# A change to a kernel

A Trainium2 kernel in raw Bass. Each change is traced through the code before it is run; then its result is given, and at the end why.

## The inputs

From the reference program:

~~~python
kernel_name = 'mk_xattn_ffn_d2_seqx_r4_5eabf1'
~~~

The reference program's inputs, by name, type and shape:

~~~text
x: float32 [16, 256, 256]
ctx_1024: float32 [16, 256, 256]
mask_1x1xSxS2_if1: int32 [1, 1, 256, 256]
L0_xattn_Wq: float32 [256, 256]
L0_xattn_bq: float32 [256]
L0_xattn_Wk: float32 [256, 256]
L0_xattn_bk: float32 [256]
L0_xattn_Wv: float32 [256, 256]
L0_xattn_bv: float32 [256]
L0_xattn_Wo: float32 [256, 256]
L0_xattn_bo: float32 [256]
L0_ffn_router_w: float32 [256, 16]
L0_ffn_router_b: float32 [16]
L0_ffn_gate_up_proj: float32 [16, 256, 512]
L0_ffn_gate_up_bias: float32 [16, 512]
L0_ffn_down_proj: float32 [16, 256, 256]
L0_ffn_down_bias: float32 [16, 256]
L1_xattn_Wq: float32 [256, 256]
L1_xattn_bq: float32 [256]
L1_xattn_Wk: float32 [256, 256]
L1_xattn_bk: float32 [256]
L1_xattn_Wv: float32 [256, 256]
L1_xattn_bv: float32 [256]
L1_xattn_Wo: float32 [256, 256]
L1_xattn_bo: float32 [256]
L1_ffn_w_gate: int32 [768, 256]
L1_ffn_w_up: int32 [768, 256]
L1_ffn_w_down: int32 [256, 768]
~~~

## The kernel

This version passes the check below. Parts that the changes do not touch are left out, as marked.

~~~python
from contextlib import ExitStack
import numpy as np
import concourse.bass as bass
from concourse import mybir
ALU = mybir.AluOpType
ACT = mybir.ActivationFunctionType
F32 = mybir.dt.float32
F32R = mybir.dt.float32r
F16 = mybir.dt.float16
BF16 = mybir.dt.bfloat16
I32 = mybir.dt.int32
U32 = mybir.dt.uint32
AX_X = mybir.AxisListType.X
P = 128
D = 256
KC = D // P
TOKENS = 4096
H = 16
E = 16
DH = D // H
UNIT = 256
UNITS = TOKENS // UNIT
QT = UNIT // P
EPS = 1e-5
MSTEP = 32768.0
# ... lines 26 to 31 stand in the diff
        @block.gpsimd
# ... lines 33 to 43 stand in the diff
        ps_s = ctx.enter_context(nc.psum_tensor(f"{tag}_ps_s", [P, 2, QT, UNIT], F32))
        ps_t = ctx.enter_context(nc.psum_tensor(f"{tag}_ps_t", [P, 2, QT, UNIT], F32))
        ps_o = ctx.enter_context(nc.psum_tensor(f"{tag}_ps_o", [P, 2, 2, UNIT], F32))
        ps_a = ctx.enter_context(nc.psum_tensor(f"{tag}_ps_a", [P, 2, UNIT], F32))
        ps_b = ctx.enter_context(nc.psum_tensor(f"{tag}_ps_b", [P, 2, UNIT], F32))
        w_raw = sb("w_raw", [P, 4, D])
        wq = sb("wq", [P, 2, KC, D], F32R)
        wk = sb("wk", [P, 2, KC, D], F32R)
        wv = sb("wv", [P, 2, KC, D], F32R)
        wo = sb("wo", [P, 2, 4, D], F32R)
        bq = sb("bq", [P, 2])
        bk = sb("bk", [P, 2])
        bv = sb("bv", [P, D])
# ... lines 57 to 64 stand in the diff
        cin = sb("cin", [P, 2, KC, UNIT])
        chi = sb("chi", [P, 2, KC, UNIT], F32R)
        clo = sb("clo", [P, 2, KC, UNIT], F32R)
        qs = sb("qs", [P, 2, 8, UNIT], F16)
        ks = sb("ks", [P, 2, 8, UNIT], F16)
        v1 = sb("v1", [P, 2, QT, H, 32])
        stats = sb("stats", [P, QT, 6])
        mv = sb("mv", [P, QT, 2])
        rstd = sb("rstd", [P, QT])
        xn = sb("xn", [P, QT, D])
        xhi = sb("xhi", [P, KC, UNIT], F32R)
        xlo = sb("xlo", [P, KC, UNIT], F32R)
# ... lines 77 to 85 stand in the diff
        yout = sb("yout", [P, 2, QT, D])
        w_loaded = sem("w_loaded")
# ... lines 88 to 93 stand in the diff
            @block.sync
            def _(sp):
                sp.dma_start(bq[:], w["bq"]).then_inc(const_loaded, 16)
# ... lines 97 to 104 stand in the diff
                    sp.dma_start(w_raw[:, 0:4 if name == "wo" else 2, :], w[name]).then_inc(w_loaded, 16)
            @block.gpsimd
            def _(pool):
                nc.gpsimd.memset(ident[:], 0.0).then_inc(gp, 1)
                nc.gpsimd.memset(ident16[:], 0.0).then_inc(gp, 1)
                nc.gpsimd.memset(v1[:], 1.0).then_inc(gp, 1)
                nc.gpsimd.memset(half[:], -0.5).then_inc(gp, 1)
                pool.wait_ge(gp, 4)
                for m in (ident, ident16):
                    nc.gpsimd.affine_select(out=m[:], in_=m[:], compare_op=ALU.not_equal, fill=1.0, base=0,
                                            pattern=[[-1, P]], channel_multiplier=1).then_inc(gp, 1)
# ... lines 116 to 122 stand in the diff
                    dve.wait_ge(w_loaded, 16 * (n + 1))
                    if name == "wq":
                        nc.vector.tensor_scalar(w_raw[:, 0:c], w_raw[:, 0:c], DH ** -0.5, None, ALU.mult).then_inc(const_ready, 1)
                        done += 1
                        dve.wait_ge(const_ready, done)
                    nc.vector.tensor_copy(dst[:, 0], w_raw[:, 0:c]).then_inc(const_ready, 1)
# ... lines 129 to 137 stand in the diff
        xn_done = sem("xn_done"); xt_done = sem("xt_done"); xhi_done = sem("xhi_done"); xlo_done = sem("xlo_done")
        chi_done = sem("chi_done"); clo_done = sem("clo_done"); xbo_done = sem("xbo_done")
        q_done = sem("q_done"); k_done = sem("k_done"); v_done = sem("v_done")
        qh_done = sem("qh_done"); ql_done = sem("ql_done"); kh_done = sem("kh_done"); kl_done = sem("kl_done")
        v1_done = sem("v1_done"); qs_stacked = sem("qs_stacked"); ks_stacked = sem("ks_stacked")
        s_done = sem("s_done"); max_done = sem("max_done"); mtr_done = sem("mtr_done"); mh_done = sem("mh_done")
# ... lines 144 to 156 stand in the diff
            step(-2, 0, False, False, True)
            step(-1, 1, False, True, True)
            with eng.Fori(0, UNITS // 2 - 1) as r:
# ... lines 160 to 163 left out
        def start(eng, sems):
            for s in sems:
                eng.sem_inc(s, CREDIT)
        with nc.Block() as block:
            @block.sync
            def _(sp):
                def load(u, b):
                    sp.wait_ge(xn_done, c1 + 2 * (u - 1))
                    sp.wait_ge(xbo_done, c1 + u - 1)
                    for q, view in enumerate(x_in(u)):
                        sp.dma_start(xin[:, b, q], view).then_inc(x_loaded[b], 16)
                    sp.wait_ge(clo_done, c1 + u - 1)
                    sp.sem_inc(apart, 1)
                    sp.dma_start(cin[:, b], ctx_t(u)).then_inc(ctx_loaded[b], 16)
                def step(u, b, t, s, p):
                    if not s and not t:
                        load(0, 0)
                        load(1, 1)
                    if s:
# ... lines 183 to 189 stand in the diff
                            sp.wait_ge(st_done, c1 + 16 * u + 16)
                            sp.sem_inc(apart, 1)
                        for dst, stacked, hi, lo, hi_done, lo_done, order in (
                                (qs, qs_stacked, 0, 1, qh_done, ql_done, (0, 2, 1)),
                                (ks, ks_stacked, 2, 3, kh_done, kl_done, (0, 1, 2))):
                            parts = (hi, lo, hi) if dst is qs else (hi, hi, lo)
                            sp.wait_ge(hi_done, c1 + u + 3)
                            for n in order:
                                if parts[n] == lo:
                                    sp.wait_ge(lo_done, c1 + u + 3)
                                for par in range(2):
                                    row = 64 * par + 16 * n
# ... lines 202 to 221 left out
                for b in range(2):
                    sp.wait_ge(stored[b], 16 + 32 * (UNITS // 2))
            @block.gpsimd
# ... lines 225 to 231 stand in the diff
                    pool.wait_ge(xn_done, c1 + 2 * n)
                    pool.sem_inc(apart, 1)
# ... lines 234 to 239 stand in the diff
                    nc.gpsimd.tensor_copy(chi[:, b], cin[:, b]).then_inc(chi_done, 1)
                    pool.wait_ge(chi_done, c1 + n + 1)
                    nc.gpsimd.tensor_tensor(clo[:, b], cin[:, b], chi[:, b].bitcast(F32), ALU.subtract).then_inc(clo_done, 1)
                    pool.wait_ge(x_loaded[b], (n - b) * 16 + 32)
                    pool.wait_ge(y_done, c1 + n - 1)
# ... lines 245 to 250 stand in the diff
                start(act, counters["act"])
# ... lines 252 to 370 stand in the diff
                                                           bv[:].rearrange("p (h d) -> p h d", d=DH), ALU.add)
                        last.then_inc(v1_done, 1)
                    if t:
                        dve.wait_ge(wo_done, c1 + u + 1)
                        dve.wait_ge(xbo_done, c1 + u + 1)
# ... lines 376 to 380 left out
                        nc.vector.tensor_tensor(yout[:, b], ps_b[:], xbo[:, b], ALU.add).then_inc(y_done, 1)
                run_units(dve, step)
            @block.tensor
            def _(pe):
                start(pe, counters["pe"])
                def three(out, pairs):
                    ops = [(x, y) for ah, al, bh, bl in pairs for x, y in ((ah, bh), (ah, bl), (al, bh))]
                    for i, (x, y) in enumerate(ops):
                        last = nc.tensor.matmul(out, x, y, start=i == 0, stop=i == len(ops) - 1)
# ... lines 390 to 459 stand in the diff
                        last.then_inc(v_done, 1)
# ... lines 461 to 472 stand in the diff
def routed_experts(nc, x_in, x_out, w):
    T = TOKENS // P
    C = 4
    CH = T // C
    K = 4
# ... lines 478 to 482 left out
    with ExitStack() as ctx:
        def sb(name, shape, dt=F32):
            return ctx.enter_context(nc.sbuf_tensor(f"ex_{name}", shape, dt))
        def sem(name):
            return ctx.enter_context(nc.semaphore(f"ex_{name}"))
# ... lines 488 to 495 left out
        ident = sb("ident", [P, P]); ident16 = sb("ident16", [P, P], F16)
        apart = sem("apart")
        with ExitStack() as rctx:
            def rt(name, shape, dt=F32):
                return rctx.enter_context(nc.sbuf_tensor(f"rt_{name}", shape, dt))
            def rsem(name):
                return rctx.enter_context(nc.semaphore(f"rt_{name}"))
# ... lines 503 to 505 left out
            ps_t = rctx.enter_context(nc.psum_tensor("rt_ps_t", [P, 512], F32))
# ... lines 507 to 512 left out
            xin = rt("xin", [P, 2, C, D]); xn = rt("xn", [P, 2, C, D]); xh = rt("xh", [P, 2, C, 2, D], F16)
# ... lines 514 to 520 left out
            stats_done = rsem("stats_done"); mv_done = rsem("mv_done"); var_done = rsem("var_done"); rstd_done = rsem("rstd_done")
            xn_done = rsem("xn_done"); hi_done = rsem("hi_done"); lo_done = rsem("lo_done")
            xt_done = rsem("xt_done"); xt_copied = rsem("xt_copied"); lg_done = rsem("lg_done"); lg_added = rsem("lg_added")
# ... lines 524 to 530 left out
            with nc.Block() as block:
# ... lines 532 to 652 left out
                def _(pe):
# ... lines 654 to 667 left out
                    for s in (xt_done, lg_done):
                        pe.sem_inc(s, CREDIT)
                    chunks(pe, step)
            ex = rt("ex", [P, T, K]); total = rt("total", [P, T])
# ... lines 672 to 678 stand in the diff
            step_done = rsem("step_done"); ex_done = rsem("ex_done"); took_done = rsem("took_done"); rank_done = rsem("rank_done")
            lanes_done = rsem("lanes_done"); groups_done = rsem("groups_done"); added = rsem("added"); inverted = rsem("inverted")
            with nc.Block() as block:
                @block.vector
                def _(dve):
                    n = 0
                    def then(ins):
                        nonlocal n
                        n += 1
                        ins.then_inc(step_done, 1)
                        dve.wait_ge(step_done, n)
                    nc.vector.tensor_tensor(ex[:], best[:, :, 0:K], best[:, :, 0:1].to_broadcast([P, T, K]), ALU.subtract).then_inc(ex_done, 1)
# ... lines 691 to 707 left out
                    then(nc.vector.reduce_sum(tiles[:], over[:], axis=AX_X))
                    then(nc.vector.tensor_tensor_scan(end[:], one_e[:], tiles[:], 0.0, ALU.mult, ALU.add))
                    then(nc.vector.tensor_tensor(first[:], end[:], tiles[:], ALU.subtract))
                    then(nc.vector.tensor_scalar(first[:], first[:], float(R), None, ALU.mult))
                    then(nc.vector.tensor_tensor(rank[:], upto[:].rearrange("p e t -> p t e"), sums[:], ALU.subtract))
                    then(nc.vector.tensor_tensor(rank[:], rank[:], ps_r[:, 1].rearrange("p (t e) -> p t e", e=E), ALU.add))
                    then(nc.vector.tensor_tensor(rank[:], rank[:], first[:].unsqueeze(1).to_broadcast([P, T, E]), ALU.add))
# ... lines 715 to 728 stand in the diff
                            dve.wait_ge(added, t - 3)
                        nc.vector.tensor_tensor(at_lane[:, s], lanef[:, t].unsqueeze(2).to_broadcast([P, K, P]),
                                                row_iota[:].unsqueeze(1).to_broadcast([P, K, P]), ALU.is_equal).then_inc(lanes_done, 1)
                        for k in range(K):
                            nc.vector.tensor_scalar(at_group[:, s, k], half_iota[:], groupf[:, t, k:k + 1], token_id[:, t:t + 1],
                                                    ALU.is_equal, ALU.mult).then_inc(groups_done, 1)
                    then(nc.vector.tensor_tensor(past[:], end[0:1].unsqueeze(1).to_broadcast([1, TILES, E]),
# ... lines 736 to 759 left out
        with ExitStack() as cctx:
            def cb(name, shape, dt=F32):
                return cctx.enter_context(nc.sbuf_tensor(f"cp_{name}", shape, dt))
            def csem(name):
                return cctx.enter_context(nc.semaphore(f"cp_{name}"))
# ... lines 765 to 768 left out
            rows = cb("rows", [P, 2, 2, 2 * D], F16)
# ... lines 770 to 776 left out
            y_done = csem("y_done"); y_copied = csem("y_copied")
# ... lines 778 to 790 left out
            def at(i, each=1):
# ... lines 792 to 903 left out
        with ExitStack() as mctx:
            def mb(name, shape, dt=F32):
                return mctx.enter_context(nc.sbuf_tensor(f"cb_{name}", shape, dt))
            def msem(name):
                return mctx.enter_context(nc.semaphore(f"cb_{name}"))
            ps_s = mctx.enter_context(nc.psum_tensor("cb_ps_s", [P, 2, 512], F32))
# ... lines 910 to 998 left out
def gated_ffn(nc, x_in, x_out, w):
    U = 512
    UN = TOKENS // U
    QT = U // P
    HC = 768 // P
    S = float(np.float32(1.0 / 127.0))
    with ExitStack() as ctx:
        def sb(name, shape, dt=F32):
            return ctx.enter_context(nc.sbuf_tensor(f"ff_{name}", shape, dt))
        def sem(name):
            return ctx.enter_context(nc.semaphore(f"ff_{name}"))
# ... lines 1010 to 1017 left out
        ident = sb("ident", [P, P]); half = sb("half", [P, QT])
        xin = sb("xin", [P, 2, QT, D])
        xres = sb("xres", [P, 2, QT, D])
        stats = sb("stats", [P, QT, 6]); mv = sb("mv", [P, QT, 2]); rstd = sb("rstd", [P, QT])
        xn = sb("xn", [P, QT, D])
        xhi = sb("xhi", [P, KC, U], F32R); xlo = sb("xlo", [P, KC, U], F32R)
# ... lines 1024 to 1061 left out
        c1 = CREDIT
        x_loaded = [sem("x_loaded0"), sem("x_loaded1")]
        res_loaded = [sem("res_loaded0"), sem("res_loaded1")]
        stats_done = sem("stats_done"); mv_done = sem("mv_done"); rs1 = sem("rs1"); rstd_done = sem("rstd_done")
        xn_done = sem("xn_done"); xt_done = sem("xt_done"); xhi_done = sem("xhi_done"); xlo_done = sem("xlo_done")
# ... lines 1067 to 1086 left out
        with nc.Block() as block:
# ... lines 1088 to 1200 left out
            def _(pe):
                start(pe, counters["pe"])
                def step(u, b, n, g, d):
                    for j in range(HC):
# ... lines 1205 to 1214 left out
                        if d and j < 4:
# ... lines 1216 to 1218 left out
                            toks = slice(j * P, j * P + P)
# ... lines 1220 to 1232 left out
def build(nc, ins, out, only=None):
    x = ins["x"]
    scratch = lambda name: nc.dram_tensor(name, [TOKENS, D], F32, kind="Internal").ap()
    x1 = out if only == "L0" else scratch("x1")
    x2 = out if only == "MOE" else scratch("x2")
    x3 = out if only == "L1" else scratch("x3")
    def natural(a):
        return lambda u: [a[bass.ds(u * UNIT + q * P, P), :] for q in range(2)]
    def wide(a):
        return lambda u: a[bass.ds(u * 512, 512), :].rearrange("(q p) d -> p q d", p=P)
    def by_position(a):
        v = a.rearrange("(b n) d -> n b d", b=16)
        return lambda u: [v[bass.ds(u * 16 + 8 * q, 8)] for q in range(2)]
    def weights(layer):
        w = {n: ins[f"{layer}_{n}"] for n in ("wq", "wk", "wv", "wo", "bq", "bk", "bv", "bo")}
        for n in ("wq", "wk", "wv", "wo"):
            w[n] = w[n].rearrange("(c p) n -> p c n", p=P)
        return w
    def tiles(a):
        return a.rearrange("(q p) k -> p q k", p=P)
# ... lines 1253 to 1263 stand in the diff
def layout(i):
    a = {"x": i["x"].reshape(TOKENS, D)}
    ctx = i["ctx_1024"]
    a["ctxT0"] = ctx.transpose(2, 0, 1).reshape(D, TOKENS)
# ... lines 1268 to 1275 stand in the diff
            a[f"{layer}_b{n}"] = i[f"{layer}_xattn_b{n}"][_ORDER].reshape(2, P).T
        a[f"{layer}_wv"] = i[f"{layer}_xattn_Wv"].T
        wo = np.zeros((H, 2, DH, D), np.float32)
        wo[:, 0] = i[f"{layer}_xattn_Wo"].T.reshape(H, DH, D)
        a[f"{layer}_wo"] = wo.reshape(2 * D, D)
# ... lines 1281 to 1293 left out
def kernel(**inputs):
# ... lines 1295 to 1298 left out
    ins = {k[3:]: nc.dram_tensor(k, v.shape, mybir.dt.from_np(v.dtype), kind="ExternalInput").ap() for k, v in arrays.items()}
# ... lines 1300 to 1303 left out
~~~

## The check

Each version is built for the chip and then run in the instruction-level simulator with its race detector on. The run must end, and the outputs must be finite and agree with the reference within bounds. A version can fail by a data race, a semaphore race, a deadlock, NaN or inf, wrong values, a read of memory that it has not written, or a refusal by the build. The simulator fills memory that was never written with NaN and refuses most reads of bytes that still belong to an earlier tile.

## Change 1, to the kernel above

~~~diff
--- before.py
+++ after.py
@@ -26,6 +26,7 @@
 MASKED = 65280.0 * MSTEP
 SLOT_ROWS = 256
 TILES = 80
+LAG = 3
 CREDIT = 16
 def clear(nc, sems):
     with nc.Block() as block:
@@ -33,11 +34,14 @@
         def _(pool):
             for s in sems:
                 pool.sem_clear(s)
-def attention(nc, tag, x_in, x_out, ctx_t, w, mask_q, mask_k):
+def attention(nc, tag, x_in, x_out, ctx_t, w, masks, kinds):
     with ExitStack() as ctx:
         def sb(name, shape, dt=F32):
             return ctx.enter_context(nc.sbuf_tensor(f"{tag}_{name}", shape, dt))
         sems = []
+        span = P if kinds else UNIT
+        rows_s = 48 + (8 if kinds else 0)
+        rows_t = rows_s + 2
         def sem(name):
             sems.append(ctx.enter_context(nc.semaphore(f"{tag}_{name}")))
             return sems[-1]
@@ -57,8 +61,9 @@
         bo = sb("bo", [P, D])
         ident = sb("ident", [P, P])
         ident16 = sb("ident16", [P, P], BF16)
-        mraw = sb("mraw", [P, 2, QT, UNIT], I32)
-        mbias = sb("mbias", [P, 2, QT, UNIT], BF16)
+        if masks:
+            mraw = sb("mraw", [P, 2, QT, UNIT], I32)
+            mbias = sb("mbias", [P, 2, QT, UNIT], BF16)
         half = sb("half", [P, QT])
         xin = sb("xin", [P, 2, QT, D])
         xbo = sb("xbo", [P, 2, QT, D])
@@ -77,9 +82,9 @@
         nat = sb("nat", [P, 4, 2, UNIT], F16)
         mx = sb("mx", [P, QT, H])
         mt = sb("mt", [H, 2, UNIT], F16)
-        pt = sb("pt", [P, 4, QT, UNIT])
-        rec = sb("rec", [P, 2, UNIT])
-        recs = sb("recs", [P, 2, UNIT])
+        pt = sb("pt", [P, 8, QT, span])
+        rec = sb("rec", [P, UNIT])
+        recs = sb("recs", [P, UNIT])
         an = sb("an", [P, 2, UNIT])
         ahi = sb("ahi", [P, 4, UNIT], F32R)
         alo = sb("alo", [P, 4, UNIT], F32R)
@@ -88,6 +93,8 @@
         w_used = sem("w_used")
         const_loaded = sem("const_loaded")
         const_ready = sem("const_ready")
+        ks_set = sem("ks_set")
+        kinds_loaded = sem("kinds_loaded")
         gp = sem("gp_setup")
         apart = sem("apart")
         with nc.Block() as block:
@@ -97,8 +104,14 @@
                 sp.dma_start(bk[:], w["bk"]).then_inc(const_loaded, 16)
                 sp.dma_start(bv[:], w["bv"].partition_broadcast(P)).then_inc(const_loaded, 16)
                 sp.dma_start(bo[:], w["bo"].partition_broadcast(P)).then_inc(const_loaded, 16)
-                sp.dma_start(mraw[:, 0], mask_q).then_inc(const_loaded, 16)
-                sp.dma_start(mraw[:, 1], mask_k).then_inc(const_loaded, 16)
+                for i in range(2):
+                    if masks:
+                        sp.dma_start(mraw[:, i], masks[i]).then_inc(const_loaded, 16)
+                if kinds:
+                    sp.wait_ge(ks_set, 2)
+                    for par in range(2):
+                        for dst, rows in zip((qs, ks), kinds):
+                            sp.dma_start(dst[64 * par + 48:64 * par + 56].rearrange("p b j t -> p (b j t)"), rows).then_inc(kinds_loaded, 16)
                 for n, name in enumerate(("wq", "wk", "wv", "wo")):
                     if n:
                         sp.wait_ge(w_used, n)
@@ -116,7 +129,7 @@
             @block.vector
             def _(dve):
                 for top in (32, 96):
-                    nc.vector.memset(ks[top:top + 32], -MSTEP)
+                    nc.vector.memset(ks[top:top + 32], -MSTEP).then_inc(ks_set, 1)
                 done = 0
                 for n, (name, dst) in enumerate((("wq", wq), ("wk", wk), ("wv", wv), ("wo", wo))):
                     c = 4 if name == "wo" else 2
@@ -129,9 +142,12 @@
                     done += 1
                     dve.wait_ge(const_ready, done)
                     nc.vector.tensor_tensor(dst[:, 1], w_raw[:, 0:c], dst[:, 0].bitcast(F32), ALU.subtract).then_inc(w_used, 1)
-                dve.wait_ge(const_loaded, 96)
+                dve.wait_ge(const_loaded, 96 if masks else 64)
+                if kinds:
+                    dve.wait_ge(kinds_loaded, 64)
                 nc.vector.tensor_scalar(bq[:], bq[:], DH ** -0.5, None, ALU.mult)
-                nc.vector.tensor_scalar(mbias[:], mraw[:], 0.0, -MASKED, ALU.is_equal, ALU.mult)
+                if masks:
+                    nc.vector.tensor_scalar(mbias[:], mraw[:], 0.0, -MASKED, ALU.is_equal, ALU.mult)
         c1 = CREDIT
         x_loaded = [sem("x_loaded0"), sem("x_loaded1")]; ctx_loaded = [sem("ctx_loaded0"), sem("ctx_loaded1")]
         stats_done = sem("stats_done"); mv_done = sem("mv_done"); rs1 = sem("rs1"); rstd_done = sem("rstd_done")
@@ -144,13 +160,13 @@
         ml_done = sem("ml_done"); m_stacked = sem("m_stacked")
         st_done = sem("st_done"); exp_done = sem("exp_done"); pv_done = sem("pv_done")
         rec_done = sem("rec_done"); recs_done = sem("recs_done"); an_done = sem("an_done")
-        ahi_done = sem("ahi_done"); alo_done = sem("alo_done"); wo_done = sem("wo_done"); y_done = sem("y_done")
+        ahi_done = sem("ahi_done"); alo_done = sem("alo_done"); alo3_done = sem("alo3_done"); wo_done = sem("wo_done"); y_done = sem("y_done")
         stored = [sem("stored0"), sem("stored1")]
         counters = {
             "act": [xhi_done, qh_done, kh_done, mh_done, exp_done, ahi_done],
-            "dve": [stats_done, mv_done, xn_done, xlo_done, ql_done, kl_done, v1_done, max_done, ml_done,
-                    rec_done, recs_done, an_done, alo_done, y_done],
-            "pool": [rs1, rstd_done, chi_done, clo_done, xbo_done],
+            "dve": [stats_done, mv_done, xlo_done, ql_done, kl_done, v1_done, max_done, ml_done,
+                    rec_done, recs_done, an_done, alo3_done, y_done],
+            "pool": [rs1, rstd_done, xn_done, chi_done, clo_done, xbo_done, alo_done],
             "pe": [xt_done, q_done, k_done, v_done, s_done, mtr_done, st_done, pv_done, wo_done],
         }
         def run_units(eng, step):
@@ -183,7 +199,7 @@
                         for i, done in ((0, mh_done), (1, ml_done)):
                             sp.wait_ge(done, c1 + u + 2)
                             for par in range(2):
-                                row = 64 * par + 48 + i
+                                row = 64 * par + rows_s + i
                                 sp.dma_start(qs[row:row + 1, 1 - b], mt[8 * par:8 * par + 8, i, :]).then_inc(m_stacked, 16)
                     if p:
                         if t:
@@ -225,7 +241,12 @@
             def _(pool):
                 start(pool, counters["pool"])
                 def step(u, b, t, s, p):
+                    def part_low(g):
+                        pool.wait_ge(ahi_done, c1 + 4 * u + g + 1)
+                        nc.gpsimd.tensor_tensor(alo[:, g], an[:, g % 2], ahi[:, g].bitcast(F32), ALU.subtract).then_inc(alo_done, 1)
                     if not p:
+                        for g in range(3 if t else 0):
+                            part_low(g)
                         return
                     n = u + 2
                     pool.wait_ge(mv_done, c1 + 2 * n + 2)
@@ -234,6 +255,12 @@
                     nc.gpsimd.tensor_scalar(rstd[:], mv[:, :, 1], EPS, None, ALU.add).then_inc(rs1, 1)
                     pool.wait_ge(rs1, c1 + n + 1)
                     nc.gpsimd.tensor_tensor(rstd[:], rstd[:], half[:], ALU.pow).then_inc(rstd_done, 1)
+                    pool.wait_ge(rstd_done, c1 + n + 1)
+                    pool.wait_ge(xt_done, c1 + n)
+                    pool.sem_inc(apart, 1)
+                    for q in range(QT):
+                        nc.gpsimd.tensor_scalar(xn[:, q], xin[:, b, q], mv[:, q, 0:1], rstd[:, q:q + 1],
+                                                ALU.subtract, ALU.mult).then_inc(xn_done, 1)
                     pool.wait_ge(ctx_loaded[b], (n - b) * 8 + 16)
                     pool.wait_ge(v_done, c1 + n - 1)
                     pool.sem_inc(apart, 1)
@@ -245,6 +272,8 @@
                     for q in range(QT):
                         last = nc.gpsimd.tensor_tensor(xbo[:, b, q], xin[:, b, q], bo[:], ALU.add)
                     last.then_inc(xbo_done, 1)
+                    for g in range(3 if t else 0):
+                        part_low(g)
                 run_units(pool, step)
             @block.scalar
             def _(act):
@@ -252,119 +281,111 @@
                 def step(u, b, t, s, p):
                     def exps(h):
                         act.wait_ge(st_done, c1 + 16 * u + h + 1)
-                        act.wait_ge(pv_done, c1 + 16 * u + h - 3)
-                        nc.scalar.activation(pt[:, h % 4], ps_t[:, h % 2], ACT.Exp).then_inc(exp_done, 1)
+                        act.wait_ge(pv_done, c1 + 4 * u + h // 4 - 1)
+                        nc.scalar.activation(pt[:, h % 8], ps_t[:, h % 2, :, 0:span], ACT.Exp).then_inc(exp_done, 1)
                     def part_high(g):
-                        act.wait_ge(an_done, c1 + 2 * u + g + 1)
+                        act.wait_ge(an_done, c1 + 4 * u + g + 1)
                         act.wait_ge(wo_done, c1 + u)
-                        nc.scalar.copy(ahi[:, 2 * g:2 * g + 2], an[:]).then_inc(ahi_done, 1)
-                    for h in range(H):
-                        if t:
-                            exps(h)
-                        if h == 9 and p:
+                        nc.scalar.copy(ahi[:, g], an[:, g % 2]).then_inc(ahi_done, 1)
+                    def project_high(part, done, ps, bias, high_done):
+                        if s or t:
+                            act.wait_ge(qs_stacked, 96 * (u + 2))
+                            act.wait_ge(ks_stacked, 96 * (u + 2))
+                        act.wait_ge(done, c1 + u + 3)
+                        for m in range(2):
+                            last = nc.scalar.activation(nat[:, part, m], ps[:, m], ACT.Identity, bias=bias[:, m:m + 1])
+                        last.then_inc(high_done, 1)
+                    for step_h in range(H + LAG):
+                        if s and step_h == 18:
+                            act.wait_ge(mtr_done, c1 + u + 2)
+                            if t:
+                                act.wait_ge(m_stacked, 64 * (u + 1))
+                            nc.scalar.activation(mt[:, 0, :], ps_a[0:H, 0, :], ACT.Copy, scale=1.0 / MSTEP).then_inc(mh_done, 1)
+                        if t and step_h >= LAG:
+                            exps(step_h - LAG)
+                        if p and step_h == 9:
                             act.wait_ge(xt_done, c1 + u + 3)
                             act.wait_ge(q_done, c1 + u + 2)
                             nc.scalar.copy(xhi[:], ps_a[:]).then_inc(xhi_done, 1)
-                        if h == 12 and t:
-                            part_high(0)
-                    if s:
-                        act.wait_ge(mtr_done, c1 + u + 2)
-                        if not t:
-                            pass
-                        else:
-                            act.wait_ge(m_stacked, 64 * (u + 1))
-                        nc.scalar.activation(mt[:, 0, :], ps_b[0:H, 0, :], ACT.Copy, scale=1.0 / MSTEP).then_inc(mh_done, 1)
+                        if p and step_h == 12:
+                            project_high(0, q_done, ps_a, bq, qh_done)
+                        if p and step_h == 14:
+                            project_high(2, k_done, ps_b, bk, kh_done)
+                        if t and step_h in (11, 15):
+                            part_high((step_h - 11) // 4)
                     if t:
-                        part_high(1)
-                    if p:
-                        if s or t:
-                            act.wait_ge(qs_stacked, 96 * (u + 2))
-                            act.wait_ge(ks_stacked, 96 * (u + 2))
-                        act.wait_ge(q_done, c1 + u + 3)
-                        for m in range(2):
-                            last = nc.scalar.activation(nat[:, 0, m], ps_a[:, m], ACT.Identity, bias=bq[:, m:m + 1])
-                        last.then_inc(qh_done, 1)
-                        act.wait_ge(k_done, c1 + u + 3)
-                        for m in range(2):
-                            last = nc.scalar.activation(nat[:, 2, m], ps_b[:, m], ACT.Identity, bias=bk[:, m:m + 1])
-                        last.then_inc(kh_done, 1)
+                        part_high(2)
+                        part_high(3)
                 run_units(act, step)
             @block.vector
             def _(dve):
                 start(dve, counters["dve"])
                 def step(u, b, t, s, p):
                     n = u + 2
-                    def norm_a(g):
-                        dve.wait_ge(pv_done, c1 + 16 * u + 8 * g + 8)
-                        dve.wait_ge(recs_done, c1 + 2 * u + g)
-                        nc.vector.reciprocal(rec[:], ps_o[:, g]).then_inc(rec_done, 1)
-                    def norm_b(g):
-                        dve.wait_ge(rec_done, c1 + 2 * u + g + 1)
-                        dve.wait_ge(an_done, c1 + 2 * u + g)
+                    def normalise(g):
+                        dve.wait_ge(pv_done, c1 + 4 * u + g + 1)
+                        dve.wait_ge(recs_done, c1 + 4 * u + g)
+                        nc.vector.reciprocal(rec[:], ps_o[:, g % 2, g // 2]).then_inc(rec_done, 1)
+                        dve.wait_ge(rec_done, c1 + 4 * u + g + 1)
+                        dve.wait_ge(an_done, c1 + 4 * u + g)
                         dve.sem_inc(apart, 1)
                         nc.vector.stream_shuffle(recs[:], rec[:], [16 + i % 16 for i in range(32)]).then_inc(recs_done, 1)
-                        dve.wait_ge(recs_done, c1 + 2 * u + g + 1)
-                        dve.wait_ge(ahi_done, c1 + 2 * u + g)
-                        dve.wait_ge(alo_done, c1 + 2 * u + g)
-                        nc.vector.tensor_tensor(an[:], ps_o[:, g], recs[:], ALU.mult).then_inc(an_done, 1)
-                    def part_low(g):
-                        dve.wait_ge(ahi_done, c1 + 2 * u + g + 1)
-                        nc.vector.tensor_tensor(alo[:, 2 * g:2 * g + 2], an[:], ahi[:, 2 * g:2 * g + 2].bitcast(F32),
-                                                ALU.subtract).then_inc(alo_done, 1)
-                    for h in range(H):
-                        if s:
+                        dve.wait_ge(recs_done, c1 + 4 * u + g + 1)
+                        dve.wait_ge(ahi_done, c1 + 4 * u + g - 1)
+                        if g < 2:
+                            dve.wait_ge(alo_done, c1 + 3 * u)
+                            dve.wait_ge(alo3_done, c1 + u)
+                        else:
+                            dve.wait_ge(alo_done, c1 + 3 * u + g - 1)
+                        nc.vector.tensor_tensor(an[:, g % 2], ps_o[:, g % 2, g // 2], recs[:], ALU.mult).then_inc(an_done, 1)
+                    def project_low(part, hi_done, ps, bias, stacked, lo_done):
+                        dve.wait_ge(hi_done, c1 + n + 1)
+                        if s or t:
+                            dve.wait_ge(stacked, 96 * n)
+                        for m in range(2):
+                            last = nc.vector.scalar_tensor_tensor(nat[:, part, m], ps[:, m], bias[:, m:m + 1],
+                                                                  nat[:, part - 1, m], ALU.add, ALU.subtract)
+                        last.then_inc(lo_done, 1)
+                    for h in range(H + LAG):
+                        if s and h < H:
                             dve.wait_ge(s_done, c1 + 16 * (u + 1) + h + 1)
                             if h == 0:
                                 dve.wait_ge(mtr_done, c1 + u + 1)
-                            nc.vector.reduce_max(mx[:, :, 8 * (h % 2) + h // 2], ps_s[:, h % 2], AX_X).then_inc(max_done, 1)
+                            nc.vector.reduce_max(mx[:, :, 8 * (h % 2) + h // 2], ps_s[:, h % 2, :, 0:span], AX_X).then_inc(max_done, 1)
                         if p and h == 1:
                             dve.wait_ge(x_loaded[b], (n - b) * 16 + 32)
                             for q in range(QT):
                                 nc.vector.bn_stats(stats[:, q], xin[:, b, q]).then_inc(stats_done, 1)
                             for q in range(QT):
                                 dve.wait_ge(stats_done, c1 + 2 * n + 1 + q)
-                                dve.wait_ge(rstd_done, c1 + n)
+                                dve.wait_ge(xn_done, c1 + 2 * n)
                                 dve.sem_inc(apart, 1)
                                 nc.vector.bn_aggr(mv[:, q], stats[:, q]).then_inc(mv_done, 1)
-                        if p and h == 4:
-                            dve.wait_ge(rstd_done, c1 + n + 1)
-                            dve.wait_ge(xt_done, c1 + n)
-                            for q in range(QT):
-                                nc.vector.tensor_scalar(xn[:, q], xin[:, b, q], mv[:, q, 0:1], rstd[:, q:q + 1],
-                                                        ALU.subtract, ALU.mult).then_inc(xn_done, 1)
-                        if p and h == 9:
+                        if p and h == 10:
                             dve.wait_ge(xhi_done, c1 + n + 1)
                             dve.wait_ge(q_done, c1 + n)
                             nc.vector.tensor_tensor(xlo[:], ps_a[:], xhi[:].bitcast(F32), ALU.subtract).then_inc(xlo_done, 1)
-                        if t and h == 10:
-                            norm_a(0)
-                        if t and h == 11:
-                            norm_b(0)
-                        if t and h == 13:
-                            part_low(0)
+                        if p and h == 13:
+                            project_low(1, qh_done, ps_a, bq, qs_stacked, ql_done)
+                        if p and h == 15:
+                            project_low(3, kh_done, ps_b, bk, ks_stacked, kl_done)
+                        if t and h in (9, 13):
+                            normalise((h - 9) // 4)
                     if s:
                         dve.wait_ge(mh_done, c1 + u + 2)
                         if t:
                             dve.wait_ge(m_stacked, 64 * (u + 1))
-                        nc.vector.scalar_tensor_tensor(mt[:, 1, :], ps_b[0:H, 0, :], 1.0 / MSTEP, mt[:, 0, :],
+                        nc.vector.scalar_tensor_tensor(mt[:, 1, :], ps_a[0:H, 0, :], 1.0 / MSTEP, mt[:, 0, :],
                                                        ALU.mult, ALU.subtract).then_inc(ml_done, 1)
                     if t:
-                        norm_a(1)
-                        norm_b(1)
-                        part_low(1)
+                        normalise(2)
+                        normalise(3)
+                        dve.wait_ge(ahi_done, c1 + 4 * u + 4)
+                        nc.vector.tensor_tensor(alo[:, 3], an[:, 1], ahi[:, 3].bitcast(F32), ALU.subtract).then_inc(alo3_done, 1)
                     if p:
-                        for part, done, hi_done, ps, bias, lo_done in (
-                                (1, q_done, qh_done, ps_a, bq, ql_done), (3, k_done, kh_done, ps_b, bk, kl_done)):
-                            dve.wait_ge(hi_done, c1 + n + 1)
-                            if s or t:
-                                dve.wait_ge(qs_stacked if part == 1 else ks_stacked, 96 * n)
-                            for m in range(2):
-                                last = nc.vector.scalar_tensor_tensor(nat[:, part, m], ps[:, m], bias[:, m:m + 1],
-                                                                      nat[:, part - 1, m], ALU.add, ALU.subtract)
-                            last.then_inc(lo_done, 1)
                         dve.wait_ge(v_done, c1 + n + 1)
                         if t:
-                            dve.wait_ge(pv_done, c1 + 16 * u + 16)
+                            dve.wait_ge(pv_done, c1 + 4 * u + 4)
                         for q in range(QT):
                             last = nc.vector.tensor_tensor(v1[:, b, q, :, 0:DH],
                                                            ps_a[:, q].rearrange("p (h d) -> p h d", d=DH),
@@ -390,70 +411,83 @@
                     return last
                 def step(u, b, t, s, p):
                     n = u + 2
-                    def values(h):
-                        pe.wait_ge(exp_done, c1 + 16 * u + h + 1)
-                        if h % 8 == 0:
-                            pe.wait_ge(an_done, c1 + 2 * u + h // 8 - 1)
-                        j, i = h % 4, h // 4
+                    def values(g):
+                        pe.wait_ge(exp_done, c1 + 16 * u + 4 * g + 4)
+                        pe.wait_ge(an_done, c1 + 4 * u + g - 1)
                         for kt in range(QT):
-                            last = nc.tensor.matmul(ps_o[32 * j:32 * j + 32, i // 2, i % 2], v1[:, b, kt, h],
-                                                    pt[:, h % 4, kt], start=kt == 0, stop=kt == QT - 1,
-                                                    tile_position=(0, 32 * j))
+                            for j in range(4):
+                                h = 4 * g + j
+                                out = ps_o[32 * j:32 * j + 32, g % 2, g // 2]
+                                if kinds:
+                                    last = nc.tensor.matmul(out[:, kt * P:kt * P + P], v1[:, b, kt, h], pt[:, h % 8, kt],
+                                                            start=True, stop=True, tile_position=(0, 32 * j))
+                                else:
+                                    last = nc.tensor.matmul(out, v1[:, b, kt, h], pt[:, h % 8, kt],
+                                                            start=kt == 0, stop=kt == QT - 1, tile_position=(0, 32 * j))
                         last.then_inc(pv_done, 1)
-                    for h in range(H):
-                        base = 64 * (h % 2)
-                        if s:
+                    for step_h in range(H + LAG):
+                        if s and step_h < H:
+                            h, base = step_h, 64 * (step_h % 2)
                             if h == 0:
                                 pe.wait_ge(qs_stacked, 96 * (u + 2))
                                 pe.wait_ge(ks_stacked, 96 * (u + 2))
                             pe.wait_ge(max_done, c1 + 16 * (u + 1) + h - 1)
                             for q in range(QT):
-                                nc.tensor.matmul(ps_s[:, h % 2, q], ident16[:], mbias[:, 0, q], start=True, stop=False)
-                                last = nc.tensor.matmul(ps_s[:, h % 2, q], qs[base:base + 48, 1 - b, h // 2, q * P:q * P + P],
-                                                        ks[base:base + 48, 1 - b, h // 2, :], start=False, stop=True)
+                                if masks:
+                                    nc.tensor.matmul(ps_s[:, h % 2, q], ident16[:], mbias[:, 0, q], start=True, stop=False)
+                                seen = slice(q * P, q * P + P) if kinds else slice(0, UNIT)
+                                last = nc.tensor.matmul(ps_s[:, h % 2, q, 0:span], qs[base:base + rows_s, 1 - b, h // 2, q * P:q * P + P],
+                                                        ks[base:base + rows_s, 1 - b, h // 2, seen], start=not masks, stop=True)
                             last.then_inc(s_done, 1)
-                        if t:
+                        if t and step_h >= LAG:
+                            h = step_h - LAG
+                            base = 64 * (h % 2)
                             if h == 0:
                                 pe.wait_ge(m_stacked, 64 * (u + 1))
                             pe.wait_ge(exp_done, c1 + 16 * u + h - 1)
                             for k in range(QT):
-                                nc.tensor.matmul(ps_t[:, h % 2, k], ident16[:], mbias[:, 1, k], start=True, stop=False)
-                                last = nc.tensor.matmul(ps_t[:, h % 2, k], ks[base:base + 50, b, h // 2, k * P:k * P + P],
-                                                        qs[base:base + 50, b, h // 2, :], start=False, stop=True)
+                                if masks:
+                                    nc.tensor.matmul(ps_t[:, h % 2, k], ident16[:], mbias[:, 1, k], start=True, stop=False)
+                                seen = slice(k * P, k * P + P) if kinds else slice(0, UNIT)
+                                last = nc.tensor.matmul(ps_t[:, h % 2, k, 0:span], ks[base:base + rows_t, b, h // 2, k * P:k * P + P],
+                                                        qs[base:base + rows_t, b, h // 2, seen], start=not masks, stop=True)
                             last.then_inc(st_done, 1)
-                            if h >= 2:
-                                if h == 2:
+                            if h in (5, 9, 13):
+                                if h == 5:
                                     pe.wait_ge(v1_done, c1 + u + 1)
-                                values(h - 2)
-                        if p and h == 7:
+                                values((h - 5) // 4)
+                        if p and step_h == 7:
                             pe.wait_ge(xn_done, c1 + 2 * n + 2)
                             pe.wait_ge(v1_done, c1 + n)
                             for q in range(QT):
                                 for c in range(KC):
                                     last = nc.tensor.transpose(ps_a[:, c, q * P:q * P + P], xn[:, q, c * P:c * P + P], ident[:])
                             last.then_inc(xt_done, 1)
+                        if p and step_h == 11:
+                            pe.wait_ge(xlo_done, c1 + n + 1)
+                            for m in range(2):
+                                cols = slice(m * P, m * P + P)
+                                last = three(ps_a[:, m], [(wq[:, 0, c, cols], wq[:, 1, c, cols], xhi[:, c], xlo[:, c]) for c in range(KC)])
+                            last.then_inc(q_done, 1)
+                        if p and step_h == 13:
+                            pe.wait_ge(clo_done, c1 + n + 1)
+                            pe.wait_ge(y_done, c1 + u)
+                            for m in range(2):
+                                cols = slice(m * P, m * P + P)
+                                last = three(ps_b[:, m], [(wk[:, 0, c, cols], wk[:, 1, c, cols], chi[:, b, c], clo[:, b, c]) for c in range(KC)])
+                            last.then_inc(k_done, 1)
+                        if s and step_h == 17:
+                            pe.wait_ge(max_done, c1 + 16 * (u + 1) + 16)
+                            pe.wait_ge(ql_done, c1 + n + 1 if p else c1 + n)
+                            pe.wait_ge(v1_done, c1 + n)
+                            for q in range(QT):
+                                last = nc.tensor.transpose(ps_a[0:H, 0, q * P:q * P + P], mx[:, q, :], ident[:])
+                            last.then_inc(mtr_done, 1)
                     if t:
-                        values(14)
-                        values(15)
-                    if s:
-                        pe.wait_ge(max_done, c1 + 16 * (u + 1) + 16)
-                        pe.wait_ge(y_done, c1 + u)
-                        for q in range(QT):
-                            last = nc.tensor.transpose(ps_b[0:H, 0, q * P:q * P + P], mx[:, q, :], ident[:])
-                        last.then_inc(mtr_done, 1)
+                        values(3)
                     if p:
-                        pe.wait_ge(xlo_done, c1 + n + 1)
-                        for m in range(2):
-                            cols = slice(m * P, m * P + P)
-                            last = three(ps_a[:, m], [(wq[:, 0, c, cols], wq[:, 1, c, cols], xhi[:, c], xlo[:, c]) for c in range(KC)])
-                        last.then_inc(q_done, 1)
-                        pe.wait_ge(clo_done, c1 + n + 1)
+                        pe.wait_ge(ql_done, c1 + n + 1)
                         pe.wait_ge(ml_done, c1 + u + 2 if s else c1)
-                        for m in range(2):
-                            cols = slice(m * P, m * P + P)
-                            last = three(ps_b[:, m], [(wk[:, 0, c, cols], wk[:, 1, c, cols], chi[:, b, c], clo[:, b, c]) for c in range(KC)])
-                        last.then_inc(k_done, 1)
-                        pe.wait_ge(ql_done, c1 + n + 1)
                         for q in range(QT):
                             toks = slice(q * P, q * P + P)
                             last = three(ps_a[:, q], [(chi[:, b, c, toks], clo[:, b, c, toks], wv[:, 0, c], wv[:, 1, c]) for c in range(KC)])
@@ -461,12 +495,14 @@
                     if t:
                         if p:
                             pe.wait_ge(kl_done, c1 + n + 1)
-                        elif s:
-                            pe.wait_ge(ml_done, c1 + u + 2)
-                        pe.wait_ge(alo_done, c1 + 2 * u + 2)
+                        pe.wait_ge(alo_done, c1 + 3 * u + 3)
                         for q in range(QT):
                             toks = slice(q * P, q * P + P)
-                            last = three(ps_b[:, q], [(ahi[:, i, toks], alo[:, i, toks], wo[:, 0, i], wo[:, 1, i]) for i in range(4)])
+                            for g in range(4):
+                                if g == 3 and q == 0:
+                                    pe.wait_ge(alo3_done, c1 + u + 1)
+                                for i, (x, y) in enumerate(((ahi, 0), (ahi, 1), (alo, 0))):
+                                    last = nc.tensor.matmul(ps_b[:, q], x[:, g, toks], wo[:, y, g], start=g + i == 0, stop=g + i == 5)
                         last.then_inc(wo_done, 1)
                 run_units(pe, step)
         clear(nc, sems)
@@ -672,7 +708,7 @@
             hot = rt("hot", [P, T, K, E]); prod = rt("prod", [P, T, K, E]); took = rt("took", [P, T, E], BF16)
             sums = rt("sums", [P, T, E]); upto = rt("upto", [P, E, T]); rank = rt("rank", [P, T, E])
             over = rt("over", [P, E, E]); tiles = rt("tiles", [P, E]); end = rt("end", [P, E]); first = rt("first", [P, E])
-            posf = rt("posf", [P, T, K]); lane = rt("lane", [P, T, K], U32); group = rt("group", [P, T, K], U32)
+            posf = rt("posf", [P, T, K]); lane = rt("lane", [P, T, K], U32);
             lanef = rt("lanef", [P, T, K], F16); groupf = rt("groupf", [P, T, K])
             past = rt("past", [1, TILES, E]); owner = rt("owner", [1, TILES]); tokenf = rt("tokenf", [P, NH])
             at_lane = rt("at_lane", [P, 4, K, P], F16); at_group = rt("at_group", [P, 4, K, NH], F16)
@@ -715,14 +751,10 @@
                     then(nc.vector.tensor_tensor(prod[:], hot[:], rank[:].unsqueeze(2).to_broadcast([P, T, K, E]), ALU.mult))
                     then(nc.vector.reduce_sum(posf[:], prod[:], axis=AX_X))
                     then(nc.vector.tensor_copy(pos[:], posf[:]))
-                    nc.vector.tensor_scalar(lane[:], pos[:], P - 1, None, ALU.bitwise_and).then_inc(step_done, 1)
-                    then(nc.vector.tensor_scalar(group[:], pos[:], 7, None, ALU.logical_shift_right))
-                    n += 1
-                    dve.wait_ge(step_done, n)
-                    nc.vector.tensor_copy(lanef[:], lane[:]).then_inc(step_done, 1)
-                    then(nc.vector.tensor_copy(groupf[:], group[:]))
-                    n += 1
-                    dve.wait_ge(step_done, n)
+                    then(nc.vector.tensor_scalar(lane[:], pos[:], P - 1, None, ALU.bitwise_and))
+                    then(nc.vector.tensor_copy(lanef[:], lane[:]))
+                    then(nc.vector.tensor_tensor(groupf[:], posf[:], lanef[:], ALU.subtract))
+                    then(nc.vector.tensor_scalar(groupf[:], groupf[:], 1.0 / P, None, ALU.mult))
                     for t in range(T):
                         s = t % 4
                         if t >= 4:
@@ -1253,11 +1285,11 @@
     def ctx_units(a):
         return lambda u: a[:, bass.ds(u * UNIT, UNIT)].rearrange("(c p) t -> p c t", p=P)
     if only in (None, "L0"):
-        attention(nc, "l0", natural(x), natural(x1), ctx_units(ins["ctxT0"]), weights("L0"), tiles(ins["mask"]), tiles(ins["maskT"]))
+        attention(nc, "l0", natural(x), natural(x1), ctx_units(ins["ctxT0"]), weights("L0"), (tiles(ins["mask"]), tiles(ins["maskT"])), None)
     if only in (None, "MOE"):
         routed_experts(nc, ins["x1in"] if only else x1, x2, ins)
     if only in (None, "L1"):
-        attention(nc, "l1", by_position(ins["x1in"] if only else x2), by_position(x3), ctx_units(ins["ctxT1"]), weights("L1"), tiles(ins["near"]), tiles(ins["near"]))
+        attention(nc, "l1", by_position(ins["x1in"] if only else x2), by_position(x3), ctx_units(ins["ctxT1"]), weights("L1"), None, (ins["kinds_q"], ins["kinds_k"]))
     if only in (None, "FFN"):
         gated_ffn(nc, wide(ins["x1in"] if only else x3), wide(out), ins)
 _ORDER = np.array([(4 * jj + 2 * m + par) * DH + d for m in range(2) for par in range(2) for d in range(DH) for jj in range(4)])
@@ -1268,8 +1300,9 @@
     a["ctxT1"] = ctx.transpose(2, 1, 0).reshape(D, TOKENS)
     a["mask"] = i["mask_1x1xSxS2_if1"][0, 0]
     a["maskT"] = a["mask"].T
-    pos = np.arange(UNIT) // 16
-    a["near"] = (pos[:, None] == pos[None, :]).astype(np.int32)
+    at = np.tile(np.arange(8)[:, None] == np.arange(P)[None, :] // 16, (1, 2 * 8 * UNIT // P))
+    a["kinds_q"] = np.where(at, MSTEP, 0).astype(np.float16)
+    a["kinds_k"] = np.where(at, 0, -MASKED / MSTEP).astype(np.float16)
     for layer in ("L0", "L1"):
         for n in ("q", "k"):
             a[f"{layer}_w{n}"] = i[f"{layer}_xattn_W{n}"].T[:, _ORDER]
~~~

### Trace

1. Hunks in order.
 - `LAG = 3`. `attention` takes `masks, kinds`; `span`, `rows_s` (48 or 56) and `rows_t` are new.
 - `mraw`/`mbias` become conditional. `pt` grows to 8 slots. `rec`/`recs` shrink to `[P, UNIT]`.
 - `ks_set` and `kinds_loaded` are new, with DMAs of kind rows into partitions 48–55 and 112–119 of `qs` and `ks`. Setup waits change.
 - `alo3_done` is added. `xn_done` and `alo_done` move to the Pool counters.
 - Max rows go to `64 * par + rows_s + i`.
 - Pool gains the `xn` writes and `part_low(0..2)`.
 - ACT reorders `exps`, `part_high` and `project_high`. DVE gains `normalise(g)` and `project_low`.
 - PE groups `values` by four heads, moves q/k/transposes into the loop, and puts the max transpose in `ps_a`.
 - The router derives `groupf` by subtraction. `build` and `layout` pass kinds.

2. Kinds operands. Is the shape right? `at` is `[8, 128]` tiled 32 times, so `[8, 4096]`, which equals 2·8·256 per row. `-MASKED / MSTEP` is -65280, inside fp16's 65504. A query row holds 32768 at its own kind, and the key row there holds 0 for the same kind and -65280 otherwise, so the product is 0 or -MASKED. Half-units of 128 hold 8 positions of 16 tokens, so no pair crosses halves. `ks_set` orders the memset before the DMAs; 64 is four DMAs of 16. Rows 56 and 57 of `ks` keep -MSTEP. This closes.

3. Space. `pt` for l0 is 8·2·256·4 = 16 KiB, up 8 KiB, while `rec` and `recs` give back 2 KiB. The buffers printed come to roughly 125 KiB, far under 208. PSUM stays at 4+4+4+2+2 = 16 KiB.

4. `pt` slots. `exps(h)` waits `pv_done, c1 + 4 * u + h // 4 - 1`. Slot h%8 was last read by head h-8, in group h//4 - 2, whose completion makes the count 4u + h//4 - 1. For h=0 it is 4u-1, the previous unit's group 2 (heads 8–11). Closed by that wait.

5. `ps_o` banks. Group g uses bank g%2, half g//2. Could PE write beside a DVE read there? `values(g)` waits `an_done, c1 + 4 * u + g - 1`, meaning group g-2 has been normalised. In the accumulating form, `start=kt == 0` clears the bits of one bank and quadrant; the Trainium skill's page on PSUM says data survives that clear, and the four j are four quadrants. No open group in the same quadrant is disturbed.

6. Prologue, step(-2) and step(-1). In step(-2), n=0. DVE fills `mv`, Pool writes `xn` and then transposes run at step_h 7, q at 11, k at 13, v at the end after `ql_done`. Pool waits `y_done, c1 + n - 1` = 15; the credit of 16 meets it. In step(-1), n=1, the wait is 16, met as well. The max transpose at step_h 17 waits `ql_done` and `v1_done`, so `ps_a` is free, and v then waits `ml_done`. The k matmul of step(-1) overwrites `ps_b` after `ks_stacked` 96, which follows `kl_done`. Both steps run through.

7. First full step, u=0, with t, s and p true, n=2. Pool's order is: `rstd`, `xn`, `chi`, `clo`, then `pool.wait_ge(x_loaded[b], ...)`, then `pool.wait_ge(y_done, c1 + n - 1)`, then `xbo`, then `for g in range(3 if t else 0): part_low(g)`. The `y_done` wait is for 16 + 1 = 17.

 Who supplies the seventeenth count? `start` gives 16, and each t step adds one at `nc.vector.tensor_tensor(yout[:, b], ps_b[:], xbo[:, b], ALU.add).then_inc(y_done, 1)`. Steps -2 and -1 have t false. So 17 is unit 0's own output, in this very step; that fits the buffer rule, as `xbo[:, 0]` is read for unit 0 and rewritten for unit 2.

8. Can unit 0's y come without Pool's `part_low`? The DVE y waits `wo_done, c1 + u + 1` = 17. PE before the output projection waits `alo_done, c1 + 3 * u + 3` = 19. `alo_done` starts at 16 and is now incremented only in Pool's `part_low`; the increment on DVE was removed with the old `part_low`. All three calls of this step stand after the `y_done` wait in Pool's program. Pool's waits execute in program order, so none of them is reached.

9. Does a nearer wait stop things sooner? DVE after its loop calls `normalise(2)`, which has `dve.wait_ge(alo_done, c1 + 3 * u + g - 1)` = 16 + 1 = 17. That also needs Pool's `part_low(0)`. The earlier calls `normalise(0)` and `normalise(1)` ask for 16 and pass. So DVE stops at `normalise(2)`, Pool at `y_done` 17, and the DVE instruction that would make it 17 lies later in DVE's own program. PE stops too: after `values(3)` it needs `ql_done`, `ml_done`, then `alo_done` 19.

10. Could another path release Pool? The left-out lines 376–380 stand between DVE's waits and the y instruction, after DVE's blocked position, so they cannot run first. Lines 160–163 stand in `run_units`; the guard `3 if t else 0` after the p-only block, and `Fori(0, UNITS // 2 - 1)`, show the steady step with t and p together. Before the change the same `y_done` wait was harmless, because low parts were computed on DVE, ahead of y, and needed nothing that stands behind that wait in Pool's program (`xbo_done, c1 + u + 1` = 17 was already set by step(-2)). No credit covers the difference.

11. Remaining places, briefly. The router: `posf` is an integer and `lanef` is its remainder below 128, exact in fp16; the difference times 1/128 is exact. `sem_inc(apart, 1)` stands beside the moved `xn`. In the output projection, `start=g + i == 0` and `stop=g + i == 5` hit g=0,i=0 and g=3,i=2 only, once each over the loop.

12. Weighing. Nothing in the prologue of the first attention layer shows a race or a bad operand. The first steady step then closes a cycle on every schedule: Pool waits for y of unit 0, y sits behind DVE's `normalise(2)` and PE's output projection, and both wait for low parts that Pool issues only after its wait. The forecast is a hang in layer l0 at unit 0.

Verdict before the run: it deadlocks (chance of passing: 3 in 100).

### Result

The version deadlocked.

~~~text
DeadlockException: Deadlock detected!
simulate(): machine quiescent with 43 timeline(s) still parked — deadlock:
  core 0 I-10673: parked on SemWait { wait: SyncWait { sync_type: semaphore, id: 122, ant_name: Some("l0_xbo_done"), wait_mode: sem_ge_reg, wait_value: None, wait_reg: Some("SP_tmp_209") }, receive_overhead_ns: 0 }
  core 0 I-1306: parked on SemWait { wait: SyncWait { sync_type: semaphore, id: 146, ant_name: Some("l0_alo_done"), wait_mode: sem_ge_reg, wait_value: None, wait_reg: Some("DVE_tmp_1303") }, receive_overhead_ns: 7 }
  core 0 I-2223: parked on SemWait { wait: SyncWait { sync_type: semaphore, id: 146, ant_name: Some("l0_alo_done"), wait_mode: sem_ge_reg, wait_value: None, wait_reg: Some("PE_tmp_2220") }, receive_overhead_ns: 29 }
[cut]
~~~

## Trying a fix

Steps 7 and 8 found this cycle. The message parks DVE and PE on `l0_alo_done`, matching step 9's two waits, and SP on `l0_xbo_done`; its register values are unprinted and the list is cut. Pool must issue `part_low` ahead of its `y_done` wait.

~~~diff
--- before.py
+++ after.py
@@ -269,10 +269,10 @@
                     nc.gpsimd.tensor_tensor(clo[:, b], cin[:, b], chi[:, b].bitcast(F32), ALU.subtract).then_inc(clo_done, 1)
                     pool.wait_ge(x_loaded[b], (n - b) * 16 + 32)
+                    for g in range(3 if t else 0):
+                        part_low(g)
                     pool.wait_ge(y_done, c1 + n - 1)
                     for q in range(QT):
                         last = nc.gpsimd.tensor_tensor(xbo[:, b, q], xin[:, b, q], bo[:], ALU.add)
                     last.then_inc(xbo_done, 1)
-                    for g in range(3 if t else 0):
-                        part_low(g)
                 run_units(pool, step)
             @block.scalar
~~~

The low parts now need only `ahi_done`, whose chain through `an_done`, `pv_done` and `exp_done` never needs this step's `xbo`; y of unit u then frees Pool. `chi` and `clo` stay ahead, so the k matmul is fed. The later `xbo` still serves unit u + 2. The risk is a race or a wrong value in the reordered stages or the kinds layer, which the hang hid; the traced buffers look guarded, so passing is likelier than not. Chance of passing: 77 in 100.

The patched version passed the check.

The patch cures the fault: Pool issues `part_low` before its `y_done` wait, and the patched version passes, though it was not run on a chip. The change keeps all it set out to do. What is given up is that `xbo` now stands behind the three low parts in Pool's queue, though its own `y_done` wait already holds it for this step's y. The loop could as well stand before `pool.wait_ge(x_loaded[b], (n - b) * 16 + 32)`.

## Why change 1 failed

The rule comes from the code: each engine meets its waits in program order, so a wait may not stand ahead of the instruction on whose result its own count depends.

A chip would hang too, since no engine could supply the counts.

The trace in hindsight. The forecast was right. Steps 7 to 9 decided it, and they hold: the count that Pool waits for comes from DVE's output, which stands behind low parts that Pool had yet to issue. Step 10 leaned on left-out lines for the unit loop and for the lines before `yout`; the message agrees with that reading. The patched version differs from the failing one only in this order, and its pass shows that the other hunks, taken together, survive the simulator's check; no run tested any of them alone, and a run on a chip is not shown.

To carry over. When a computation moves to another engine's queue, check every wait that stands before it in that queue: none may need a result that depends on the moved computation itself in the same step.
